# A change to a kernel

A Trainium2 kernel in raw Bass. Each change is traced through the code before it is run; then its result is given, and at the end why.

## The inputs

The reference program's inputs, by name, type and shape:

~~~text
L0_attn_x: float32 [2, 1024, 128]
L0_attn_Wqkv: float32 [128, 384]
L0_attn_Wo: float32 [128, 128]
L0_ffn_sg: float32 [352, 128]
L0_ffn_su: float32 [352, 128]
L0_ffn_sd: float32 [128, 352]
L0_ffn_rg: float32 [7, 352, 128]
L0_ffn_ru: float32 [7, 352, 128]
L0_ffn_rd: float32 [7, 128, 352]
L0_ffn_wr: float32 [7, 128]
L0_ffn_rb: float32 [7]
L1_attn_ln_gamma: float32 [128]
L1_attn_ln_beta: float32 [128]
L1_attn_W_qkv: float32 [384, 128]
L1_attn_b_qkv: float32 [384]
L1_attn_W_out: float32 [128, 128]
L1_attn_b_out: float32 [128]
L1_ffn_wq: float32 [128, 128]
L1_ffn_wk: float32 [128, 128]
L1_ffn_wv: float32 [128, 128]
L1_ffn_wp: float32 [128, 128]
L1_ffn_wo: float32 [128, 128]
L1_ffn_ln1_g: float32 [128]
L1_ffn_ln1_b: float32 [128]
L1_ffn_ln2_g: float32 [128]
L1_ffn_ln2_b: float32 [128]
L1_ffn_sel_w: float32 [128, 32]
L1_ffn_keys: float32 [32, 128, 128]
L1_ffn_values: float32 [32, 128, 128]
~~~

## The kernel

This version passes the check below. Parts that the changes do not touch are left out, as marked.

~~~python
from contextlib import ExitStack, contextmanager
import numpy as np
import concourse.bass as bass
from concourse import mybir
from concourse.alu_op_type import AluOpType as ALU
F32 = mybir.dt.float32
F32R = mybir.dt.float32r
BF16 = mybir.dt.bfloat16
ACT = mybir.ActivationFunctionType
AX = mybir.AxisListType
P = 128
NB, L = 2, 1024
# ... lines 13 to 16 left out
NG = TT // GT
# ... lines 18 to 25 left out
NE0, FI = 8, 352
FCH = [(0, 128), (128, 128), (256, 96)]
NE1 = 32
SLOTS = 4
# ... lines 30 to 41 left out
class Steps:
    def __init__(self, eng, sem):
        self.eng, self.sem, self.base, self.k, self.i, self.per = eng, sem, 0, 0, None, 0
    def now(self):
        return self.base + self.k if self.i is None else self.base + self.i * self.per + self.k
    def __call__(self, ins):
        ins.then_inc(self.sem, 1)
        self.k += 1
    def settle(self):
        self.eng.wait_ge(self.sem, self.now())
    @contextmanager
    def loop(self, trips, per):
        self.base, self.k, self.per = self.base + self.k, 0, per
        with self.eng.Fori(0, trips) as i:
            self.i = i
            yield i
        assert self.k == per, (self.k, per)
        self.base, self.k, self.i = self.base + trips * per, 0, None
def two_layers(nc, A, out):
    with ExitStack() as ctx:
# ... lines 62 to 67 left out
        def sem(name):
            return ctx.enter_context(nc.semaphore(name))
# ... lines 70 to 76 left out
        g_dram = nc.dram_tensor("g_dram", [NE1, TT * P], F32)
# ... lines 78 to 89 left out
        w_rt1 = sb("w_rt1", [P, NE1])
# ... lines 91 to 120 left out
        lg, lg2 = (BIG[:, k * 1024:k * 1024 + TT * (NE1 + 8)].rearrange("p (t x) -> p t x", t=TT) for k in range(2))
        gate = BIG[:, 2048:2048 + TT * NE1].rearrange("p (t x) -> p t x", t=TT)
        GTs = BIG[0:NE1, 4096:4096 + TT * P]
        m8 = sb("m8", [P, TT, 8])
        rp = sb("rp", [P, TT, 8])
        sm = sb("sm", [P, 2, TT])
        nil = sb("nil", [P, 1])
        gb = [Qs[:].rearrange("p s t -> p (s t)")[:, k * TT * P:(k + 1) * TT * P] for k in range(2)] + \
            [Ks[:].rearrange("p s t -> p (s t)")[:, TT * P:2 * TT * P]]
        wg = Ks[:].rearrange("p s t -> p (s t)")[:, 0:4 * FI].rearrange("p (s a f) -> p s a f", s=2, a=2)
        wd = Ks[:].rearrange("p s t -> p (s t)")[:, 4 * FI:4 * FI + 6 * P].rearrange("p (s c f) -> p s c f", s=2, c=3)
        h0 = BIG[:, 0:3 * GW].rearrange("p (c t) -> p c t", c=3)
        h0p = BIG_r[:, 3 * GW:15 * GW].rearrange("p (r a c t) -> p r a c t", r=2, a=2, c=3)
        sg = SRC[:].rearrange("p t d -> p (t d)")[:, 0:3 * GW].rearrange("p (c t) -> p c t", c=3)
        xw = rt
        xwp = [t[:].rearrange("p (a t) -> p a t", a=2) for t in (Eh, El)]
        wgp = [t.rearrange("p (r k f) -> p r k f", r=2, k=2) for t in (
            PR_r[:, 2:4, :].rearrange("p a t -> p (a t)")[:, 0:4 * FI],
            Vt_r[:].rearrange("p n k d -> p (n k d)")[:, 0:4 * FI])]
        wdp = rope_r[:].rearrange("p a t -> p (a t)")[:, 0:12 * P]\
            .rearrange("p (a r c f) -> p a r c f", a=2, r=2, c=3)
        we = Ks[:].rearrange("p s t -> p (s t)")[:, 0:4 * P].rearrange("p (s a f) -> p s a f", s=2, a=2)
        XTh, XTl = (t[:].rearrange("p a t -> p (a t)") for t in (Ah, Al))
        wsp = PR_r[:, 2:4, :].rearrange("p a (s k r f) -> p (a s) k r f", s=2, k=2, r=2)
        hf, hhi, hlo = (t[:, 4 * k * GW:4 * (k + 1) * GW].rearrange("p (a t) -> p a t", a=4)
                        for k, t in enumerate((BIG, BIG_r, BIG_r)))
        acc = PR[:].rearrange("p a (b t) -> p (a b) t", b=2)[:, 0:NG, :]
        x_in = [sem(f"x_in{g}") for g in range(NG)]
        w_in, rope_in, c_in = map(sem, "w_in rope_in c_in".split())
        stage = {e: sem(f"stage_{e}") for e in ("sp", "act", "pool", "pe", "dve")}
        own_dve, own_pool, own_act = sem("own_dve"), sem("own_pool"), sem("own_act")
        rs_in, rs_ok, rs_out, src_ok, xadd_ok = map(sem, "rs_in rs_ok rs_out src_ok xadd_ok".split())
        at_in = [sem(f"at_in{s}") for s in range(2)]
        atn_ok, wo_ok, var_ok, sd_ok, xn_ok, xT_ok, xs_ok, xs_used = map(
            sem, "atn_ok wo_ok var_ok sd_ok xn_ok xT_ok xs_ok xs_used".split())
        proj_ok, split_k, stq_out, stk_out, v_ok, xres = map(
            sem, "proj_ok split_k stq_out stk_out v_ok xres".split())
        qin_ok = sem("qin_ok")
        kin_ok, split_q, lgt_ok, ex_in, ex_ok, gate_ok, gtp_ok, gt_ok = map(
            sem, "kin_ok split_q lgt_ok ex_in ex_ok gate_ok gtp_ok gt_ok".split())
        w_out_ok = sem("w_out_ok")
        wp_in, table_in, table_split, wsplit = map(sem, "wp_in table_in table_split wsplit".split())
        qk_in = [sem(f"qk_in{s}") for s in range(SLOTS)]
        m_in = [sem(f"m_in{s}") for s in range(SLOTS)]
        o_out = [sem(f"o_out{s}") for s in range(2)]
        v_ready, s_done, max_done, mt_done, mt_copied = map(
            sem, "v_ready s_done max_done mt_done mt_copied".split())
        st_done, exp_done, pv_done, o_copied = map(
            sem, "st_done exp_done pv_done o_copied".split())
        pad_in, khi_ok, qhi_ok = map(sem, "pad_in khi_ok qhi_ok".split())
        ws_in = [sem(f"ws_in{s}") for s in range(2)]
        prep_ps, prep_mul, prep_add, prep_split = map(sem, "prep_ps prep_mul prep_add prep_split".split())
        rs_done, rmax, rexp, rt_done, rev_a, rev_d, rpv = map(
            sem, "rs_done rmax rexp rt_done rev_a rev_d rpv".split())
        ro_copied = sem("ro_copied")
        rv_ready = sem("rv_ready")
        ew_in = [sem(f"ew_in{s}") for s in range(2)]
        gb_in = [sem(f"gb_in{s}") for s in range(3)]
        gt_ok_a, gt_out, hlo_ok_d = map(sem, "gt_ok_a gt_out hlo_ok_d".split())
# ... lines 180 to 185 stand in the diff
        y_out = sem("y_out")
        block = ctx.enter_context(nc.Block())
        N_CONST = 7
        def meet(eng, me, k):
            if k not in MEETINGS:
                return
            k = MEETINGS.index(k) + 1
            eng.sem_inc(stage[me], 1)
            for other in stage:
                if other != me:
                    eng.wait_ge(stage[other], k)
        BACK = [2, 4, 6, 7]
        RING = [0, 1, 7]
        MEETINGS = [3, 4, 9, 10]
        STARTS = {"sp": o_out, "pe": [st_done, rt_done, rpv], "act": [rev_a, ro_copied], "dve": [rev_d]}
        def start(eng, me):
            for signal in STARTS[me]:
                eng.sem_inc(signal, 1)
        def count(n):
            return max(n, 0) if isinstance(n, int) else n
        @block.sync
        def _(e):
            start(e, "sp")
            x_t = A["x"].rearrange("(t p) d -> p t d", p=P)
            for g in range(NG):
                e.dma_start(X[:, GT * g:GT * g + GT, :], x_t[:, GT * g:GT * g + GT, :]).then_inc(x_in[g], 16)
                if g == 0:
                    e.dma_start(ident[:], A["ident"]).then_inc(w_in, 16)
                    e.dma_start(w_qkv[:, 0, :], A["w_qkv"][:, 0, :]).then_inc(w_in, 16)
            e.dma_start(rope[:], A["rope"]).then_inc(rope_in, 16)
            for d, src, w in ((q_stack, 0, L), (k_stack, 1, L), (w_stack, 0, 2 * P)):
                e.dma_start(d[:, MROW:KR, :], A["pad"][src:src + 1, :, 0:w].broadcast_to([NH, KR - MROW, w]))\
                    .then_inc(pad_in, 16)
            loads = [(w_qkv[:, 1:3, :], A["w_qkv"][:, 1:3, :]), (w_out[:], A["w_out"]), (cols[:], A["cols"]),
                     (rows[:], A["rows"]), (rel[:], A["rel"][:, 1:3, :]), (w_rt0[:], A["w_rt0"]), (w_rt1[:], A["w_rt1"])]
            for dst, src in loads:
                e.dma_start(dst, src).then_inc(c_in, 16)
            assert len(loads) == N_CONST
            def q_out(a, g):
                b, half = g // 2, g % 2
                if a == 0:
                    e.wait_ge(split_q, g + 1)
                else:
                    e.wait_ge(qin_ok, 4 * a + g + 1)
                d = q_stack[b * H:(b + 1) * H, :, half * GW:(half + 1) * GW]
                for c in range(TERMS):
                    e.dma_start(d[:, c * DH:(c + 1) * DH, :], hl[:, 0, Q_PARTS[c], :].bitcast(F32)).then_inc(stq_out, 16)
            def k_out(a, g):
                b, half = g // 2, g % 2
                if a == 0:
                    e.wait_ge(split_k, g + 1)
                else:
                    e.wait_ge(kin_ok, 4 * a + g + 1)
                d = k_stack[b * H:(b + 1) * H, :, half * GW:(half + 1) * GW]
                for c in range(TERMS):
# ... lines 241 to 265 left out
            def attention(a):
# ... lines 267 to 285 left out
                with e.Fori(0, NH // SLOTS - 1) as i:
# ... lines 287 to 300 left out
            def relative_attention():
                def position(i, s, last):
# ... lines 303 to 306 left out
                    if not last:
                        load_rel(n + 2, s)
                with e.Fori(0, NH // 2 - 1) as i:
# ... lines 310 to 321 left out
            def load_expert(k, x, s):
                if k == 0:
                    e.dma_start(wg[:, s, :, :], A["gu"][bass.ds(x, 1)].rearrange("x p a f -> (x p) a f"))\
                        .then_inc(ew_in[s], 16)
                    e.dma_start(wd[:, s, :, :], A["dn"][bass.ds(x, 1)].rearrange("x p c f -> (x p) c f"))\
                        .then_inc(ew_in[s], 16)
                else:
                    e.dma_start(we[:, s, :, :], A["kv"][bass.ds(x, 1)].rearrange("x p a f -> (x p) a f"))\
                        .then_inc(ew_in[s], 16)
# ... lines 331 to 340 left out
            def experts(k):
# ... lines 342 to 345 left out
                for x in range([NE0, NE1][k] - 2):
# ... lines 347 to 349 left out
                    if slots <= y < [NE0, NE1][k]:
                        e.wait_ge([xw_ok, hf_ok][k], NG * (y - slots) + NG)
                        load_gate(y, y % slots)
                if k == 1:
                    e.wait_ge(hf_ok, NG * (NE1 - 1 - slots) + NG)
                    load_gate(NE1 - 1, (NE1 - 1) % slots)
# ... lines 356 to 411 left out
        def _(e):
# ... lines 413 to 420 left out
            def front(f):
                a = {1: 0, 3: 1, 4: 2}.get(f)
                a2 = {0: 0, 2: 1, 3: 2}.get(f)
                def gates(g):
                    for t in range(GT):
                        m = transpose(PS[0:NE1, g, t * P:(t + 1) * P], gate[:, GT * g + t, :])
# ... lines 427 to 439 left out
                for g in range(NG):
# ... lines 441 to 458 left out
                    else:
                        w, ne = (w_rt0[:, 0:NE0 - 1], NE0 - 1) if f == 1 else (w_rt1[:], NE1)
                        for t in range(GT):
                            c = (GT * g + t) * NE1
# ... lines 463 to 468 left out
            def attention(a):
# ... lines 470 to 481 left out
                def turned(n, s, x):
                    if x < 3:
                        e.wait_ge(exp_done, 16 * (HB + n) + (1, 2, 2)[x])
                    elif x == 6:
                        e.wait_ge(mt_copied, HB + n + (1 if isinstance(n, int) and n == NH - 1 else 2))
# ... lines 487 to 492 left out
                def values(n, s, kt):
                    e.wait_ge(exp_done, 2 + 16 * (HB + n) + 2 * kt + 2)
                    if kt == 0:
                        e.wait_ge(v_ready, HB + n + 1)
                        if not (isinstance(n, int) and HB + n == 0):
# ... lines 498 to 502 left out
                def position(n, block, s, first=False, ahead=True, rows_next=True):
                    s2 = (s + 2) % SLOTS
                    e.wait_ge(m_in[s], 32 * (NH // SLOTS * a + block + 1))
                    for kt in range(QT):
# ... lines 507 to 512 left out
                        if kt < 2 and not first:
# ... lines 514 to 535 left out
                position(0, 0, 0, first=True)
                with e.Fori(0, NH // SLOTS - 1) as i:
# ... lines 538 to 543 left out
            def relative_attention():
                def prep(n, s, p):
                    if p == 0:
                        e.wait_ge(ws_in[s], 16 * (n // 2 + 1) if isinstance(n, int) else 16 * (n[0] + 1))
                        e.wait_ge(qk_in[s], 64 * (32 + 1 + (n // 2 if isinstance(n, int) else n[0])))
                    num = n if isinstance(n, int) else n[1]
# ... lines 550 to 567 left out
                def position(i, s, last):
                    n = 2 * i + s
                    end = last and s == 1
# ... lines 571 to 601 left out
                with e.Fori(0, NH // 2 - 1) as i:
# ... lines 603 to 615 left out
            def experts0():
                zero_acc(0)
                x_parts = (XTh, XTl)
                def down(v, par, tg, c):
                    lo, w = FCH[c]
                    e.wait_ge(lo_ok, 3 * v + c + 1)
                    m = three(bank(4 + tg), [wdp[0:w, par, r, c, :] for r in range(2)],
                              [h0p[0:w, r, tg % 2, c, :] for r in range(2)], False)
                    if c == 2:
                        m.then_inc(dn_ok, 1)
                def up(place, par, tg, c, k):
# ... lines 627 to 629 left out
                    three(PS[0:w, (6 * tg + place) % 4, :], [wgp[par][:, r, k, lo:lo + w] for r in range(2)], h, True)\
                        .then_inc([g_ps, u_ps][k], 1)
                def unit(x, par, tg, first, last):
                    v = NG * x + tg
                    if tg == 0:
                        e.wait_ge(w0_ok, x + 1)
                    e.wait_ge(h_ok, count(3 * v - 2))
                    up(0, par, tg, 0, 0)
                    e.wait_ge(h_ok, count(3 * v - 1))
                    up(1, par, tg, 1, 0)
                    par2, tg2 = (par, tg - 1) if tg else (1 - par, NG - 1)
                    before = not (first and tg == 0)
                    if before:
                        down(v - 1, par2, tg2, 0)
                    e.wait_ge(sg_ok, count(3 * v))
                    e.wait_ge(xlo_ok, v + 1)
                    up(2, par, tg, 0, 1)
                    if before:
                        down(v - 1, par2, tg2, 1)
                    e.wait_ge(h_ok, count(3 * v))
                    up(3, par, tg, 1, 1)
                    e.wait_ge(sg_ok, 3 * v + 1)
                    up(4, par, tg, 2, 0)
                    if before:
                        down(v - 1, par2, tg2, 2)
                    e.wait_ge(sg_ok, 3 * v + 2)
                    up(5, par, tg, 2, 1)
                for tg in range(NG):
                    unit(0, 0, tg, True, False)
                with e.Fori(0, NE0 // 2 - 1) as i:
                    for s in range(2):
                        for tg in range(NG):
                            unit(2 * i + 1 + s, 1 - s, tg, False, False)
                for tg in range(NG):
                    unit(NE0 - 1, 1, tg, False, True)
                for c in range(3):
                    down(NG * NE0 - 1, 1, NG - 1, c)
            def experts1():
                zero_acc(1)
                def values(s, tg):
                    three(bank(4 + tg), [wsp[:, s, 1, r, :] for r in range(2)], (hhi[:, tg, :], hlo[:, tg, :]), False)\
                        .then_inc(val_ok, 1)
# ... lines 672 to 676 left out
                def unit(i, s, tg):
                    x = SLOTS * i + s
                    v = NG * x + tg
                    early = isinstance(v, int) and v < 3
                    if tg == 0:
                        e.wait_ge(wsp_ok, x + 1)
                    if not (isinstance(v, int) and v < NG):
                        e.wait_ge(hf_ok, v - 3)
                    cols_ = slice(tg * GW, (tg + 1) * GW)
                    three(bank(tg), [wsp[:, s, 0, r, :] for r in range(2)],
                          (XTh[:, cols_], XTl[:, cols_]), True).then_inc(key_ps, 1)
                    if not early:
                        low_ready(x if tg == 3 else x - 1, (tg + 1) % NG)
                        values(s if tg == 3 else (s - 1) % SLOTS, (tg + 1) % NG)
                for s in range(SLOTS):
                    for tg in range(NG):
                        unit(0, s, tg)
                with e.Fori(0, NE1 // SLOTS - 1) as i:
                    for s in range(SLOTS):
                        for tg in range(NG):
                            unit(i + 1, s, tg)
                for tg in range(1, NG):
                    low_ready(NE1 - 1, tg)
# ... lines 700 to 716 left out
        def _(e):
# ... lines 718 to 723 left out
            def layernorm(src, dst, before, done):
                for t in range(GT):
                    own(e.bn_stats(st[:, t, :], src[:, t, :]))
                own.settle()
                for t in range(GT):
                    own(e.bn_aggr(mv[:, t, :], st[:, t, :]))
                own.settle()
# ... lines 731 to 735 left out
                own.settle()
# ... lines 737 to 743 left out
            def front(f):
# ... lines 745 to 753 left out
                def rows_in(g):
# ... lines 755 to 761 left out
                    if a is not None:
# ... lines 763 to 769 left out
                        own.settle()
                    if f in (2, 3):
                        layernorm(xg, sg_, u, src_ok)
                        own.settle()
# ... lines 774 to 788 left out
            def project(f, a2, g):
# ... lines 790 to 793 left out
                if f == 0:
# ... lines 795 to 799 left out
                    own.settle()
# ... lines 801 to 806 left out
                    own.settle()
# ... lines 808 to 830 left out
                own.settle()
                if g + 1 == NG:
                    e.wait_ge(v_ok, 4 * (a2 + 1))
            def route(f):
                m = f == 4
                ne, top = (NE1, 4) if m else (NE0 - 1, 2)
# ... lines 837 to 839 left out
                own.settle()
                own(e.memset(gate[:, :, 0:1], 1.0))
                own.settle()
# ... lines 843 to 847 left out
                if not m:
                    own(e.tensor_tensor(lg2[:, :, 0:ne], ps, rows[:, 2, 0:ne].unsqueeze(1).broadcast_to([P, TT, ne]),
                                        ALU.add))
                    own.settle()
                    own(e.tensor_reduce(sm[:, 0, :], lg2[:, :, 0:ne], AX.X, ALU.max))
                    own.settle()
# ... lines 854 to 856 left out
                    own.settle()
                    own(e.reciprocal(sm[:, 1, :], sm[:, 0, :]))
                    own.settle()
                    own(e.tensor_tensor(val, val, each(sm[:, 1, :]), ALU.mult))
                    own.settle()
                else:
# ... lines 863 to 865 left out
                    own.settle()
                    own(e.reciprocal(val, val))
                    own.settle()
                own.settle()
                for t in range(TT):
                    own(e.max(m8[:, t, :], lg[:, t, 0:ne + 8]))
                own.settle()
                own(e.tensor_copy(rp[:, :, 0:top], m8[:, :, 0:top]))
                own.settle()
                for t in range(TT):
                    own(e.match_replace(lg2[:, t, 0:ne + 8], rp[:, t, :], lg[:, t, 0:ne + 8], 0.0))
                own.settle()
                g0 = gate[:, :, 0:ne] if m else gate[:, :, 1:ne + 1]
                own(e.tensor_tensor(g0, val, lg2[:, :, 0:ne], ALU.subtract))
                own.settle()
                if not m:
                    own(e.tensor_reduce(sm[:, 0, :], g0, AX.X, ALU.add))
                    own.settle()
                    own(e.reciprocal(sm[:, 1, :], sm[:, 0, :]))
                    own.settle()
                    own(e.tensor_tensor(g0, g0, each(sm[:, 1, :]), ALU.mult))
                    own.settle()
                e.sem_inc(gate_ok, 1)
                for g in range(0, NG, 2):
                    e.wait_ge(gtp_ok, NG * m + g + 1)
                    e.tensor_copy(GTs[:, g * GW:(g + 1) * GW], PS[0:NE1, g, :]).then_inc(gt_ok, 1)
                e.wait_ge(gt_ok, 2 * (1 + m))
            def attention(a):
                HB = NH * a
                if a == 0:
                    e.wait_ge(c_in, 16 * N_CONST)
                    e.sem_inc(max_done, 2)
                def row_max(n, s, qt):
                    e.wait_ge(s_done, 8 * (HB + n) + qt + 1)
                    e.tensor_reduce(M[:, s, qt:qt + 1], PS[:, 2 + 2 * (qt % 2):4 + 2 * (qt % 2), :]
                                    .rearrange("p a b -> p (a b)"), AX.X, ALU.max, negate=True).then_inc(max_done, 1)
                with e.Fori(0, NH // SLOTS) as i:
                    for s in range(SLOTS):
                        for qt in range(QT):
                            row_max(SLOTS * i + s, s, qt)
                row_sums(a, 0)
            def relative_attention():
                def prep(n, s, p):
                    e.wait_ge(prep_ps, 4 * n + p + 1)
                    e.wait_ge(prep_add, 2 * n + p // 2)
                    e.tensor_tensor(tA[:, p % 2, :], bank(6), rel[:, p % 2, (p // 2) * GW:(p // 2 + 1) * GW],
                                    ALU.mult).then_inc(prep_mul, 1)
                def row_max(n, s, qt):
                    e.wait_ge(rs_done, 8 * n + qt + 1)
                    e.tensor_reduce(M[:, s, qt:qt + 1], PS[:, 2 * (qt % 2):2 * (qt % 2) + 2, :]
                                    .rearrange("p a b -> p (a b)"), AX.X, ALU.max, negate=True).then_inc(rmax, 1)
                def position(i, s, last):
                    n = 2 * i + s
                    end = last and s == 1
                    for qt in range(QT):
                        u = 8 * n + qt
                        if qt < 7:
                            row_max(n, s, qt + 1)
                        elif not end:
                            row_max(n + 1, 1 - s, 0)
                        e.wait_ge(rt_done, 1 + u + 1)
                        if qt == 0:
                            e.wait_ge(rpv, 1 + n)
                        e.tensor_copy(PQ[:, 4:8, qt * P:(qt + 1) * P], PS[:, 5, :].rearrange("p (k q) -> p k q", k=4))\
                            .then_inc(rev_d, 1)
                        if 2 <= qt < 6 and not end:
                            prep(n + 1, 1 - s, qt - 2)
                for p in range(4):
                    prep(0, 0, p)
                row_max(0, 0, 0)
                with e.Fori(0, NH // 2 - 1) as i:
                    for s in range(2):
                        position(i, s, False)
                position(NH // 2 - 1, 0, True)
                row_sums(2, 0)
                position(NH // 2 - 1, 1, True)
            def zero_acc():
# ... lines 943 to 954 stand in the diff
                def gated(v, x, par, tg, k):
                    if tg == 0:
                        e.wait_ge(gb_in[par], 16 * (k + 1))
                    e.wait_ge(xlo_ok, count(v - 1))
                    e.tensor_tensor(xw[:, tg % 2, :], XT[:, tg * GW:(tg + 1) * GW], gb[par][:, tg * GW:(tg + 1) * GW],
                                    ALU.mult).then_inc(xw_ok, 1)
                def unit(x, par, tg, k, last):
                    v = NG * x + tg
                    if not (last and tg == NG - 1):
                        if tg < NG - 1:
                            gated(v + 1, x, par, tg + 1, k)
                        else:
                            gated(v + 1, x + 1, 1 - par, 0, k)
                    for c, (lo, w) in enumerate(FCH):
                        e.wait_ge(u_ps, 3 * v + c + 1)
                        e.wait_ge(sg_ok, 3 * v + c + 1)
                        e.wait_ge(lo_ok, count(3 * v - 2 + c))
# ... lines 972 to 983 stand in the diff
                for tg in range(NG):
# ... lines 985 to 1006 stand in the diff
                    if not (isinstance(v, int) and v < NG):
                        if tg == NG - 1:
                            e.wait_ge(hlo_ok_d, x)
                        else:
                            e.wait_ge(hlo_ok, (NG - 1) * (x - 1) + tg + 1)
                    e.scalar_tensor_tensor(hf[:, tg, :], bank(tg), 0.0, gb[third[0]][:, tg * GW:(tg + 1) * GW],
# ... lines 1013 to 1025 stand in the diff
                for g in range(NG):
                    e.tensor_copy(acc[:, g, :], bank(4 + g)).then_inc(acc_ok, 1)
            def back_in(k, g):
                e.wait_ge(wo_ok, [4, 16][k] + g + 1)
                xg = X[:, GT * g:GT * g + GT, :].rearrange("p t d -> p (t d)")
                e.tensor_tensor(xg, xg, bank(BACK[g]), ALU.add).then_inc(xres, 1)
                e.wait_ge(xres, 4 * k + g + 1)
            def front2():
                back(0)
                front(2)
            def front3():
                e.wait_ge(wp_in, 16)
                own(e.tensor_copy(wpp[:, 0, :], wp32))
                own.settle()
                e.tensor_tensor(wpp[:, 1, :], wp32, wpp[:, 0, :].bitcast(F32), ALU.subtract).then_inc(wsplit, 1)
                front(3)
            plan = [lambda: front(0), lambda: attention(0), lambda: front(1), experts0, front2,
                    lambda: attention(1), front3, relative_attention, lambda: front(4), experts1]
            for k, run in enumerate(plan):
                run()
                meet(e, "dve", k + 1)
            back(1)
            for g in range(NG):
                back_in(1, g)
        @block.scalar
        def _(e):
            start(e, "act")
            norms = [0]
            def front(f):
                a2 = {0: 0, 2: 1, 3: 2}.get(f)
                def projected(g):
                    if a2 is None or g < 0:
                        return
                    b, half = g // 2, g % 2
                    pr = 5 * g if f == 0 else 20 + 12 * (a2 - 1) + 3 * g
                    if f == 0:
                        e.wait_ge(kin_ok, g + 1)
                        e.wait_ge(stk_out, 16 * TERMS * g)
                        e.activation(hl[:, 1, 0, :], kin[half], ACT.Copy).then_inc(khi_ok, 1)
                        e.wait_ge(qin_ok, g + 1)
                        e.wait_ge(stq_out, 16 * TERMS * g)
                        e.activation(hl[:, 0, 0, :], qk[:, 0, :], ACT.Copy).then_inc(qhi_ok, 1)
                    else:
                        e.wait_ge(proj_ok, pr + 1)
                        e.wait_ge(stk_out, 16 * TERMS * (4 * a2 + g))
                        if f == 2:
                            e.activation(hl[:, 1, 0, :], bank(3), ACT.Identity, bias=cols[:, 3:4]).then_inc(khi_ok, 1)
                        else:
                            e.activation(hl[:, 1, 0, :], bank(3), ACT.Copy).then_inc(khi_ok, 1)
                        e.wait_ge(proj_ok, pr + 2)
                        e.wait_ge(stq_out, 16 * TERMS * (4 * a2 + g))
                        if f == 2:
                            e.activation(hl[:, 0, 0, :], bank(1), ACT.Identity, bias=cols[:, 2:3]).then_inc(qhi_ok, 1)
                        else:
                            e.activation(hl[:, 0, 0, :], bank(1), ACT.Copy, scale=SCALE).then_inc(qhi_ok, 1)
                    if f != 2:
                        e.wait_ge(proj_ok, pr + (5 if f == 0 else 3))
                        e.activation(Vt[:, H * b:H * b + H, half * GT:half * GT + GT, :]
                                     .rearrange("p h t d -> p t h d"),
                                     PS[:, 5, :].rearrange("p (t h d) -> p t h d", t=GT, h=H), ACT.Copy)\
                            .then_inc(v_ok, 1)
                for g in range(NG):
# ... lines 1088 to 1095 left out
                    if f < 2:
                        e.activation(xTs[:], bank(0), ACT.Copy).then_inc(xs_ok, 1)
# ... lines 1098 to 1102 left out
                if f == 1:
                    e.wait_ge(ex_in, 1)
                    e.activation(lg[:, :, 0:NE0 - 1], lg[:, :, 0:NE0 - 1], ACT.Exp).then_inc(ex_ok, 1)
                if f == 4:
                    e.wait_ge(ex_in, 2)
                    e.activation(lg[:, :, 0:NE1], PS[:, 7, :].rearrange("p (t x) -> p t x", t=TT), ACT.Exp, scale=-1.0)\
                        .then_inc(ex_ok, 1)
                if f in (1, 4):
                    for g in range(1, NG, 2):
                        e.wait_ge(gtp_ok, NG * (f // 4) + g + 1)
                        e.activation(GTs[:, g * GW:(g + 1) * GW], PS[0:NE1, g, :], ACT.Copy).then_inc(gt_ok_a, 1)
                    e.wait_ge(gt_ok_a, 2 * (f // 4) + 2)
            def attention(a):
                HB = NH * a
                def evacuate(n, s, pairs):
                    e.wait_ge(pv_done, 4 + 8 * (HB + n + 1))
                    e.wait_ge(o_out[s % 2], 1 + 16 * (16 * a + pairs))
                    e.activation(Ob[:, s % 2, :], PS[:, 6, 0:256], ACT.Copy).then_inc(o_copied, 1)
                def max_copy(n, s):
                    e.wait_ge(mt_done, HB + n + 1)
                    e.activation(MT[:, s, :], PS[0:QT, RING[1], 0:P], ACT.Copy).then_inc(mt_copied, 1)
                def position(n, s, pairs, first=False, rows_next=True):
                    for x in range(16):
                        kt, qh = x // 2, x % 2
                        if x == 4:
                            if not first:
                                evacuate(n - 1, (s - 1) % SLOTS, pairs)
                            if rows_next:
                                max_copy(n + 1, (s + 1) % SLOTS)
                        e.wait_ge(st_done, 1 + 16 * (HB + n) + x + 1)
                        if qh == 0:
                            e.wait_ge(pv_done, 8 * (HB + n) + kt + 1)
                        e.activation(PR[:, kt % 4, qh * GW:(qh + 1) * GW], bank(RING[(x if x < 4 else x + 1) % 3]),
                                     ACT.Exp, scale=SCALE).then_inc(exp_done, 1)
                e.wait_ge(c_in, 16 * N_CONST)
                max_copy(0, 0)
                position(0, 0, 0, first=True)
                with e.Fori(0, NH // SLOTS - 1) as i:
                    for s in range(1, SLOTS + 1):
                        position(SLOTS * i + s, s % SLOTS, 2 * i + (s - 1) // 2)
                for s in range(1, SLOTS):
                    position(NH - SLOTS + s, s, NH // 2 - 2 + (s - 1) // 2, rows_next=s < 3)
                evacuate(NH - 1, 3, NH // 2 - 1)
            def relative_attention():
                def exp(n, s, qt, k):
                    e.wait_ge(rmax, k + 1)
                    e.wait_ge(rt_done, 1 + k - 1) if not isinstance(k, int) or k >= 1 else None
                    e.activation(PR[:, qt % 2, :], PS[:, 2 * (qt % 2):2 * (qt % 2) + 2, :]
                                 .rearrange("p a b -> p (a b)"), ACT.Exp, bias=M[:, s, qt:qt + 1]).then_inc(rexp, 1)
                def position(i, s, last):
                    n = 2 * i + s
                    end = last and s == 1
                    for qt in range(QT):
                        u = 8 * n + qt
                        e.wait_ge(rt_done, 1 + u + 1)
                        if qt == 0:
                            e.wait_ge(rpv, 1 + n)
                        e.activation(PQ[:, 0:4, qt * P:(qt + 1) * P], PS[:, 4, :].rearrange("p (k q) -> p k q", k=4),
                                     ACT.Copy).then_inc(rev_a, 1)
                        if qt < 7:
                            exp(n, s, qt + 1, u + 1)
                        elif not end:
                            exp(n + 1, 1 - s, 0, u + 1)
                    e.wait_ge(rpv, 1 + n + 1)
                    e.wait_ge(o_out[s], 1 + 16 * (16 * 2 + i))
                    e.activation(Ob[:, s, :], PS[:, 7, 0:256], ACT.Copy).then_inc(ro_copied, 1)
                exp(0, 0, 0, 0)
                with e.Fori(0, NH // 2 - 1) as i:
                    for s in range(2):
                        position(i, s, False)
                for s in range(2):
                    position(NH // 2 - 1, s, True)
            def experts0():
                def high(v, tg, c):
                    w = FCH[c][1]
                    e.wait_ge(h_ok, 3 * v + c + 1)
                    e.wait_ge(dn_ok, count(v - 1))
                    e.activation(h0p[0:w, 0, tg % 2, c, :], h0[0:w, c, :], ACT.Copy).then_inc(hi_ok, 1)
                def high_x(v, tg):
# ... lines 1182 to 1188 stand in the diff
                        e.wait_ge(g_ps, 3 * v + c + 1)
                        e.wait_ge(h_ok, count(3 * v - 2 + c))
                        e.activation(sg[0:w, c, :], PS[0:w, (6 * tg + [0, 1, 4][c]) % 4, :], ACT.Silu).then_inc(sg_ok, 1)
                    gate(0)
                    if not (first and tg == 0):
                        high(v - 1, (tg - 1) % NG, 2)
                    gate(1)
                    if not (last and tg == NG - 1):
                        high_x(v + 1, (tg + 1) % NG)
# ... lines 1198 to 1212 stand in the diff
                    e.wait_ge(hf_ok, v + 1)
# ... lines 1214 to 1229 stand in the diff
                run()
                meet(e, "act", k + 1)
        @block.gpsimd
        def _(e):
            own = Steps(e, own_pool)
            own(e.memset(nil[:], 0.0))
            own(e.memset(Va[:], 0.0))
            own.settle()
            own(e.memset(Va[:, :, :, DH:DH + 1], 1.0))
            own.settle()
            def copy(dst, src):
                zeros = nil[:, 0:1]
                for _ in range(len(src.shape) - 2):
                    zeros = zeros.unsqueeze(1)
                return e.tensor_tensor(dst, src, zeros.broadcast_to(list(src.shape)), ALU.add)
            def front(f):
                def residual(g):
                    if f not in (2, 3) or g >= NG:
                        return
                    xg = X[:, GT * g:GT * g + GT, :]
                    e.wait_ge(src_ok, 4 * (f - 2) + g + 1)
                    ins = e.tensor_tensor(xg, xg, SRC[:, GT * g:GT * g + GT, :], ALU.add)
                    if f == 2:
                        own(ins)
                        own.settle()
                        ins = e.tensor_tensor(xg, xg, rows[:, 1, :].unsqueeze(1).broadcast_to([P, GT, P]), ALU.add)
                    ins.then_inc(xadd_ok, 1)
                if f == 3:
                    e.wait_ge(table_in, 16)
                    own(copy(Eh[:], PR[:, 3, :]))
                    own.settle()
                    e.tensor_tensor(El[:], PR[:, 3, :], Eh[:].bitcast(F32), ALU.subtract).then_inc(table_split, 1)
                residual(0)
                for g in range(NG):
                    residual(g + 1)
                    if f == 0:
                        e.wait_ge(khi_ok, g + 1)
                        e.tensor_tensor(hl[:, 1, 1, :], kin[g % 2], hl[:, 1, 0, :].bitcast(F32), ALU.subtract)\
                            .then_inc(split_k, 1)
                        e.wait_ge(qhi_ok, g + 1)
                        e.tensor_tensor(hl[:, 0, 1, :], qk[:, 0, :], hl[:, 0, 0, :].bitcast(F32), ALU.subtract)\
                            .then_inc(split_q, 1)
                    elif f in (1, 4):
                        e.wait_ge(xs_ok, 4 * f + g + 1)
                        cols_ = slice(g * GW, (g + 1) * GW)
                        if f == 1:
                            own(copy(XT[:, cols_], xTs[:]))
                        own(copy(XTh[:, cols_], xTs[:]))
                        own.settle()
                        e.tensor_tensor(XTl[:, cols_], xTs[:], XTh[:, cols_].bitcast(F32), ALU.subtract)\
                            .then_inc(xs_used, 1)
                if f in (1, 4):
                    e.wait_ge(xs_used, [4, 8][f == 4])
            def value_slot(n, s, ready):
                copy(Va[:, s, :, 0:DH], Vt[:, bass.ds(n, 1), :, :].rearrange("p n k d -> p (n k) d"))\
                    .then_inc(ready, 1)
            def attention(a):
# ... lines 1287 to 1290 left out
                with e.Fori(0, NH // SLOTS - 1) as i:
# ... lines 1292 to 1295 left out
            def relative_attention():
                def add(n, s, h):
# ... lines 1298 to 1302 left out
                    own.settle()
# ... lines 1304 to 1310 left out
                with own.loop(NH // 2 - 1, 4) as i:
# ... lines 1312 to 1319 left out
            def experts0():
# ... lines 1321 to 1329 left out
                def unit(x, tg, first, last):
                    v = NG * x + tg
                    if not (first and tg == 0):
                        low(v - 1, (tg - 1) % NG, 2)
                    if not (last and tg == NG - 1):
                        low_x(v + 1, (tg + 1) % NG)
                    low(v, tg, 0)
                    low(v, tg, 1)
                low_x(0, 0)
                for tg in range(NG):
                    unit(0, tg, True, False)
                with e.Fori(0, NE0 // 2 - 1) as i:
                    for s in range(2):
                        for tg in range(NG):
                            unit(2 * i + 1 + s, tg, False, False)
                for tg in range(NG):
                    unit(NE0 - 1, tg, False, True)
                low(NG * NE0 - 1, NG - 1, 2)
            def experts1():
                with e.Fori(0, NE1 // SLOTS) as i:
# ... lines 1350 to 1359 left out
SHAPES = {
    "x": ([TT * P, P], F32), "ident": ([P, P], F32), "w_qkv": ([P, 3, 5 * P], F32),
    "rope": ([P, 2, L], F32), "w_out": ([P, 3, P], F32), "cols": ([P, 8], F32), "rows": ([P, 3, P], F32),
    "rel": ([P, 3, L], F32), "w_rt0": ([P, 8], F32), "w_rt1": ([P, NE1], F32),
    "wpT": ([P, 2 * P], F32), "pad": ([2, KR - MROW, L], F32),
    "gu": ([NE0, P, 2, FI], F32), "dn": ([NE0, P, 3, P], F32), "kv": ([NE1, P, 2, P], F32),
}
def layout(i):
# ... lines 1368 to 1383 left out
    rb[0:NE0 - 1] = i["L0_ffn_rb"]
    rows = np.broadcast_to(np.stack([b1[2 * P:3 * P], i["L1_attn_b_out"], rb])[None], (P, 3, P))
    w_rt0 = np.zeros((P, 8), np.float32)
    w_rt0[:, 0:NE0 - 1] = i["L0_ffn_wr"].T
# ... lines 1388 to 1391 left out
    dn = np.zeros((NE0, P, 3, P), np.float32)
# ... lines 1393 to 1420 left out
~~~

## The check

Each version is built for the chip and then run in the instruction-level simulator with its race detector on. The run must end, and the outputs must be finite and agree with the reference within bounds. A version can fail by a data race, a semaphore race, a deadlock, NaN or inf, wrong values, a read of memory that it has not written, or a refusal by the build. The simulator fills memory that was never written with NaN and refuses most reads of bytes that still belong to an earlier tile. The race detector takes semaphore waits and drains, with what follows from them, as order. Queue order serves between TensorE's matmuls and transposes, except in the row-tile case below; on another engine it does not order a compute instruction's write after an earlier compute instruction's read, whatever the distance. It also counts as data races, when nothing orders them, two engines on one PSUM bank and 32-partition quadrant, reads included; two matmuls from different row tiles of one tiling mode into one bank and quadrant; and two Pool instructions in which different Q7 cores both read or both write the same 16 partitions, the cores being counted from each operand's start partition. A wait on an engine's compute instruction covers its earlier compute instructions. Most reads of SBUF or PSUM bytes last written under another tensor's name are refused, padding included.

## Change 1, to the kernel above

~~~diff
--- before.py
+++ after.py
@@ -180,6 +180,7 @@
         acc_zero = sem("acc_zero")
         g_ps, u_ps, xw_ok, sg_ok, h_ok, dn_ok, acc_ok = map(
             sem, "g_ps u_ps xw_ok sg_ok h_ok dn_ok acc_ok".split())
+        whi_ok = sem("whi_ok")
         w0_ok, xhi_ok, xlo_ok, hi_ok, lo_ok = map(sem, "w0_ok xhi_ok xlo_ok hi_ok lo_ok".split())
         key_ps, hf_ok, hhi_ok, hlo_ok, wsp_ok, val_ok = map(
             sem, "key_ps hf_ok hhi_ok hlo_ok wsp_ok val_ok".split())
@@ -943,12 +944,8 @@
                 e.memset(acc[:, 0, :], 0.0).then_inc(acc_zero, 1)
             def experts0():
                 zero_acc()
-                def weights(x, par, k):
-                    e.wait_ge(ew_in[par], 32 * (k + 1))
-                    e.wait_ge(dn_ok, count(NG * (x - 1)))
-                    own(e.tensor_copy(wgp[par][:, 0], wg[:, par]))
-                    own(e.tensor_copy(wdp[:, par, 0], wd[:, par]))
-                    own.settle()
+                def weights(x, par):
+                    e.wait_ge(whi_ok, x + 1)
                     own(e.tensor_tensor(wgp[par][:, 1], wg[:, par], wgp[par][:, 0].bitcast(F32), ALU.subtract))
                     e.tensor_tensor(wdp[:, par, 1], wd[:, par], wdp[:, par, 0].bitcast(F32), ALU.subtract)\
                         .then_inc(w0_ok, 1)
@@ -972,12 +969,12 @@
                         e.tensor_tensor(h0[0:w, c, :], PS[0:w, (6 * tg + [2, 3, 5][c]) % 4, :], sg[0:w, c, :],
                                         ALU.mult).then_inc(h_ok, 1)
                         if c == 1 and tg == 1 and not last:
-                            weights(x + 1, 1 - par, k)
-                weights(0, 0, 0)
+                            weights(x + 1, 1 - par)
+                weights(0, 0)
                 gated(0, 0, 0, 0, 0)
                 for tg in range(NG):
                     unit(0, 0, tg, 0, False)
-                with own.loop(NE0 // 2 - 1, 6) as i:
+                with own.loop(NE0 // 2 - 1, 2) as i:
                     for s in range(2):
                         for tg in range(NG):
                             unit(2 * i + 1 + s, 1 - s, tg, i + 1, False)
@@ -985,22 +982,18 @@
                     unit(NE0 - 1, 1, tg, 0, True)
             def experts1():
                 e.memset(acc[:, 0, :], 0.0).then_inc(acc_zero, 1)
-                def weights(x, s, k):
-                    e.wait_ge(ew_in[s % 2], 16 * (NE0 + k + 1))
-                    if not (isinstance(x, int) and x < SLOTS):
-                        e.wait_ge(val_ok, NG * (x - SLOTS + 1))
-                    own(e.tensor_copy(wsp[:, s, :, 0, :], we[:, s % 2]))
-                    own.settle()
+                def weights(x, s):
+                    e.wait_ge(whi_ok, NE0 + x + 1)
                     e.tensor_tensor(wsp[:, s, :, 1, :], we[:, s % 2], wsp[:, s, :, 0, :].bitcast(F32), ALU.subtract)\
                         .then_inc(wsp_ok, 1)
                 def low(x):
                     e.wait_ge(hhi_ok, NG * x + NG)
                     e.tensor_tensor(hlo[:, NG - 1, :], hf[:, NG - 1, :], hhi[:, NG - 1, :].bitcast(F32), ALU.subtract)\
                         .then_inc(hlo_ok_d, 1)
-                def unit(x, s, tg, third, turn, last=False):
+                def unit(x, s, tg, third, last=False):
                     v = NG * x + tg
                     if tg == 1 and not (last and s == SLOTS - 1):
-                        weights(x + 1, (s + 1) % SLOTS, turn)
+                        weights(x + 1, (s + 1) % SLOTS)
                     e.wait_ge(key_ps, v + 1)
                     if tg == 0:
                         e.wait_ge(gb_in[third[0]], 16 * third[1])
@@ -1013,13 +1006,13 @@
                                            ALU.max, ALU.mult).then_inc(hf_ok, 1)
                     if tg == 0 and not (isinstance(v, int) and v == 0):
                         low(x - 1)
-                weights(0, 0, 0)
+                weights(0, 0)
                 for x in range(SLOTS):
                     for tg in range(NG):
-                        unit(x, x, tg, (x % 3, 4 + x // 3 + 1 if x % 3 < 2 else x // 3 + 1), (x + 1) // 2)
+                        unit(x, x, tg, (x % 3, 4 + x // 3 + 1 if x % 3 < 2 else x // 3 + 1))
                 for x in range(SLOTS, NE1):
                     for tg in range(NG):
-                        unit(x, x % SLOTS, tg, (x % 3, 4 + x // 3 + 1 if x % 3 < 2 else x // 3 + 1), (x + 1) // 2, x >= NE1 - SLOTS)
+                        unit(x, x % SLOTS, tg, (x % 3, 4 + x // 3 + 1 if x % 3 < 2 else x // 3 + 1), x >= NE1 - SLOTS)
                 low(NE1 - 1)
             def back(k):
                 e.wait_ge([dn_ok, val_ok][k], NG * [NE0, NE1][k])
@@ -1182,7 +1175,12 @@
                     e.wait_ge(xw_ok, v + 1)
                     e.wait_ge(u_ps, count(3 * v - 3))
                     e.activation(xwp[0][:, tg % 2, :], xw[:, tg % 2, :], ACT.Copy).then_inc(xhi_ok, 1)
-                def unit(x, tg, first, last):
+                def weights(x, par, k):
+                    e.wait_ge(ew_in[par], 32 * (k + 1))
+                    e.wait_ge(dn_ok, count(NG * (x - 1)))
+                    e.activation(wgp[par][:, 0], wg[:, par], ACT.Copy)
+                    e.activation(wdp[:, par, 0], wd[:, par], ACT.Copy).then_inc(whi_ok, 1)
+                def unit(x, tg, first, last, par, k):
                     v = NG * x + tg
                     def gate(c):
                         w = FCH[c][1]
@@ -1198,15 +1196,18 @@
                     high(v, tg, 0)
                     gate(2)
                     high(v, tg, 1)
+                    if tg == 0 and not last:
+                        weights(x + 1, 1 - par, k)
+                weights(0, 0, 0)
                 high_x(0, 0)
                 for tg in range(NG):
-                    unit(0, tg, True, False)
+                    unit(0, tg, True, False, 0, 0)
                 with e.Fori(0, NE0 // 2 - 1) as i:
                     for s in range(2):
                         for tg in range(NG):
-                            unit(2 * i + 1 + s, tg, False, False)
+                            unit(2 * i + 1 + s, tg, False, False, 1 - s, i + 1)
                 for tg in range(NG):
-                    unit(NE0 - 1, tg, False, True)
+                    unit(NE0 - 1, tg, False, True, 1, 0)
                 high(NG * NE0 - 1, NG - 1, 2)
             def experts1():
                 def high(v, tg):
@@ -1214,16 +1215,27 @@
                     if not (isinstance(v, int) and v < NG):
                         e.wait_ge(val_ok, v - NG + 1)
                     e.activation(hhi[:, tg, :], hf[:, tg, :], ACT.Copy).then_inc(hhi_ok, 1)
-                def unit(i, s, tg):
+                def weights(x, s, k):
+                    e.wait_ge(ew_in[s % 2], 16 * (NE0 + k + 1))
+                    if not (isinstance(x, int) and x < SLOTS):
+                        e.wait_ge(val_ok, NG * (x - SLOTS + 1))
+                    e.activation(wsp[:, s, :, 0, :], we[:, s % 2], ACT.Copy).then_inc(whi_ok, 1)
+                def unit(i, s, tg, last=False):
                     v = NG * (SLOTS * i + s) + tg
                     high(v, tg)
+                    if tg == 0 and not (last and s == SLOTS - 1):
+                        weights(SLOTS * i + s + 1, (s + 1) % SLOTS, 2 * i + (s + 1) // 2)
+                weights(0, 0, 0)
                 for s in range(SLOTS):
                     for tg in range(NG):
                         unit(0, s, tg)
-                with e.Fori(0, NE1 // SLOTS - 1) as i:
+                with e.Fori(0, NE1 // SLOTS - 2) as i:
                     for s in range(SLOTS):
                         for tg in range(NG):
                             unit(i + 1, s, tg)
+                for s in range(SLOTS):
+                    for tg in range(NG):
+                        unit(NE1 // SLOTS - 1, s, tg, True)
             plan = [lambda: front(0), lambda: attention(0), lambda: front(1), experts0, lambda: front(2),
                     lambda: attention(1), lambda: front(3), relative_attention, lambda: front(4), experts1]
             for k, run in enumerate(plan):
~~~

### Trace

1. Hunks in order.
 - Hunk 1: new semaphore `whi_ok`.
 - Hunk 2: DVE `experts0` `weights` loses two copies, their `ew_in`/`dn_ok` waits and a settle, and gains a wait on `whi_ok`.
 - Hunk 3: call sites drop `k`; `own.loop` goes from 6 to 2.
 - Hunk 4: DVE `experts1` `weights` loses its copy, its waits and its settle; `unit` drops `turn`.
 - Hunk 5: call sites follow.
 - Hunks 6 and 7: ACT `experts0` gains `weights`, writing `wgp[par][:, 0]` and `wdp[:, par, 0]`.
 - Hunk 8: ACT `experts1` gains `weights`, writing `wsp[:, s, :, 0, :]`; its loop shrinks by one trip and the last group is unrolled.

2. Semaphore budget. The printed names plus one come to roughly 115 to 120, against the 256 on the core, of which some are reserved. The count stays within the limit.

3. Legality of the new ACT operands. `wgp[par][:, 0]` is [128, 2, 352], as is `wg[:, par]`. `wdp[:, par, 0]` is [128, 3, 128], as is `wd[:, par]`. `wsp[:, s, :, 0, :]` is [128, 2, 128], as is `we[:, s % 2]`. All lie in SBUF. ACT already writes f32r tiles by Copy (`h0p`, `xwp`, `hhi`), and the subtraction reads back whatever rounding resulted, so hi plus lo still makes the weight.

4. `own.loop(NE0 // 2 - 1, 2)`. The loop asserts `self.k == per`. Each trip has s = 0, 1, and each s reaches `c == 1 and tg == 1` once. `weights` now makes one `own` call, the `wgp` subtraction, since the `wdp` one increments `w0_ok`. That makes 2, which agrees. No settle inside the loop uses the count, and later totals follow `base + trips * per`.

5. `whi_ok` count in `experts0`. ACT increments once per expert: `weights(0, 0, 0)`, then at `tg == 0` of x = 0..6 for expert x + 1, giving 8 = NE0. The `wgp` copy carries no increment; the check's rule that a wait on an engine's compute instruction covers its earlier compute instructions closes that. DVE waits `x + 1`: 1 for expert 0, 2 for expert 1 and 8 for expert 7, the last being reached in unit x = 6 at tg = 1. The counts match.

6. `whi_ok` in `experts1`. ACT does expert 0, then the first group produces 1..4. The loop of 32/4 - 2 = 6 trips covers groups 1..6, so x = 4..27 produces 5..28. The unrolled group 7 produces 29, 30 and 31, and s = 3 is suppressed. This makes 32 increments. DVE waits `NE0 + x + 1`, from 9 to 40, and 8 + 32 = 40. `high` covers v = 0..127 still.

7. `ew_in` values. `experts0`, trip i = 0, s = 0: x = 1, `par` = 1, so `weights(2, 0, 1)` waits `ew_in[0] >= 64`, the second load in slot 0. s = 1: `weights(3, 1, 1)` waits 64 on slot 1. Last trip i = 2, s = 1: `weights(7, 1, 3)` waits 128. In `experts1` the base is 16 * 8 = 128, the four loads of 32; expert 0 waits 144. Expert 4 has k = 0 + 4 // 2 = 2 and waits 176 on slot 0, its third load. Expert 31: i = 7, s = 2, k = 15, so 384 on slot 1 = 128 + 16 * 16. All correspond.

8. Does ACT deadlock in `experts0`? After `unit(x, 0)`, v = 4x, it waits `dn_ok >= 4x`. That count comes from `down(v - 1, par2, tg2, 2)`, issued by PE in the same unit after `up(4)`, which waits `sg_ok >= 3v + 1`, met by `gate(0)`. `down` needs `lo_ok >= 3v`, hence Pool's `low(v - 1, ..., 2)`, hence ACT's `high(v - 1, ..., 2)`, already issued after `gate(0)`. PE's remaining earlier waits are `h_ok` up to 3v and `xlo_ok` v + 1, from earlier units. For x = 0 the count is 0. DVE's later stop at tg = 1 waits only for this ACT work, whose needs from DVE end at `h_ok` 3v + 2 in tg = 0. No cycle.

9. Does ACT block a load it waits for? The SP lines of `experts` are partly left out. At the old DVE stop in `experts1` (tg = 1), `hf_ok` had reached 4x + 1. ACT now stops after `high(4x)`, with the same `hf_ok`, and DVE reaches that without further ACT work. In `experts0`, DVE can reach `xw_ok` 4x + 2 without this ACT wait, past the multiple 4x that the old stop could also have met. The printed gate waits are multiples of NG, so the load needs nothing newly withheld.

10. `val_ok` in `experts1`. ACT's `weights(x + 1)` waits NG * (x - 2), the values of expert x - 3 and older. PE finishes expert x - 3's values by unit (x - 2, tg = 2), before the current expert's key for tg = 0 that ACT has already followed through `hf_ok`. Middle case x = 10: the wait is 32, the values of experts 0..7, issued by unit (8, 2). It is met.

11. Is overwriting the hi halves ordered after their readers? For expert x + 1, `dn_ok >= NG * x` covers expert x - 1's `up` and `down` matmuls on PE. DVE's old subtraction read the same hi half; it raised `w0_ok`, on which PE waited before those matmuls, so it is covered too. In `experts1`, `wsp_ok` and `val_ok` make the same chain. First writes into `PR_r`, `Vt_r` and `rope_r` follow meetings 3 and 9 of all engines.

12. Are DVE's writes of the lo halves and reads of `wg`/`we` still ordered? The waits moved to ACT come before the copies that raise `whi_ok`, so the DMA landing and the PE release reach DVE through that semaphore. `w0_ok`/`wsp_ok` then cover ACT's read as well, because DVE raised them after `whi_ok`; the SP reuse wait itself is on an unprinted line.

13. Did a removed settle guard a neighbour? `hf[:, 3]` is read by DVE's `low`, and the overwrite waits `hlo_ok_d, x`. `h0` rewrites wait `lo_ok`, and `xw` rewrites wait `xlo_ok`. The lo-half rewrites follow PE through ACT. The Vector page of the Trainium skill warns that a same-engine read-after-write needs a semaphore; the hi half is now produced by ACT, and `whi_ok` supplies it.

14. Forecast: counts, loop totals and buffer releases agree. The riskiest new access is ACT overwriting `wgp[par][:, 0]` while PE or DVE could still read it; `e.wait_ge(dn_ok, count(NG * (x - 1)))` closes it. The remaining doubt lies in unprinted SP lines. A pass is expected.

Verdict before the run: it passes the check (chance of passing: 88 in 100).

### Result

The version passed the check.

## Why change 1 passed

A near version deadlocked:

~~~text
DeadlockException: Deadlock detected!
simulate(): machine quiescent with 14 timeline(s) still parked — deadlock:
  Core 0: ACT waits for DVE, DVE waits for ACT.
  The program has branches, so an instruction said to be still to come may never run.
  Core 0: ACT is stuck at I-10225 (Activation, kernel.py:1217): hf_ok (Sem210) is 1 and must be >= 2. DVE I-7466 (TensorScalarPtr, kernel.py:1005) would add 1, but comes 1 instruction after I-7464, where DVE is stuck; 126 more instructions would add to it.
  Core 0: DVE is stuck at I-7464 (TensorT
~~~

From that version to this one:

~~~diff
--- before.py
+++ after.py
@@ -1224,5 +1224,5 @@
                     v = NG * (SLOTS * i + s) + tg
                     high(v, tg)
-                    if tg == 1 and not (last and s == SLOTS - 1):
+                    if tg == 0 and not (last and s == SLOTS - 1):
                         weights(SLOTS * i + s + 1, (s + 1) % SLOTS, 2 * i + (s + 1) // 2)
                 weights(0, 0, 0)
~~~

The easiest place to break was `experts1`, where DVE and ACT now depend on each other within one expert. In DVE's `unit`, `if tg == 1 ...` calls `weights(x + 1, ...)` ahead of the `scalar_tensor_tensor` that raises `hf_ok` for tg = 1. That `weights` now starts with `e.wait_ge(whi_ok, NE0 + x + 1)`. For expert 1 it needs 8 + 1 + 1 = 10, and only 9 increments exist: 8 from `experts0` and one from ACT's `weights(0, 0, 0)`.

ACT must therefore give the tenth without needing the second `hf_ok`. `if tg == 0 and not (last and s == SLOTS - 1):` does this: ACT has waited only for `hf_ok` 1, which DVE has already given.

In the near version the test was `tg == 1`, after `high(1, 1)` and its `e.wait_ge(hf_ok, v + 1)`, which needs 2. The message prints that circle: ACT stuck with `hf_ok` 1 of 2, and I-7466, which would add to it, behind DVE's I-7464. The name of I-7464 is cut off; it is likely the subtraction in `weights`. 1 + 1 + 126 makes the 128 increments of 32 experts by 4 groups.

The rule is in the code and message: on each in-order engine, a wait must not stand before the instruction that the other engine needs to meet it.

The trace in hindsight. The forecast was right. 

Step 9 decided it: "ACT now stops after high(4x), with the same `hf_ok`, and DVE reaches that without further ACT work". It asked only about the loads, and did not say that DVE's `whi_ok` wait stands before the `hf` write of tg = 1, so the circle the near version met was ruled out only in passing. Step 8 traced the like circle in `experts0`, but its list of PE's remaining earlier waits is not complete: it leaves out `e.wait_ge(w0_ok, x + 1)`, which hangs on `whi_ok` through DVE and was met in the expert before (or, for expert 0, by the first `weights`), and `sg_ok` 3v.

Steps 9 and 12 rested on unprinted SP lines; the pass settles in the simulator that the loads neither hang nor race. It also bears out the counts of steps 4 to 7. A chip run is not run.

To carry over. When half of a two-engine producer step moves to the other engine, check that the new increment is issued before that engine waits for anything the consumer issues only after its own new wait; one loop index later can close a circle.
